# Tidying of the weight-splitting helpers on the scalar engine and of the semaphore list for the first value-weight split

A Trainium2 kernel in raw Bass, reviewed for correctness before it was run.

## The reference

~~~python
import numpy as np
import jax
import jax.numpy as jnp
def _softmax(x, axis=-1):
    return jax.nn.softmax(x, axis=axis)
def _gelu(x):
    return jax.nn.gelu(x, approximate=True)
def _silu(x):
    return jax.nn.silu(x)
def _sigmoid(x):
    return jax.nn.sigmoid(x)
def _layernorm(x, axis=-1, eps=1e-05):
    m = jnp.mean(x, axis=axis, keepdims=True)
    v = jnp.var(x, axis=axis, keepdims=True)
    return (x - m) / jnp.sqrt(v + eps)
def _scatter_add(tgt, idx, src, axis=0):
    return tgt.at[idx].add(src)
def _segment_sum(src, seg, n):
    return jax.ops.segment_sum(src, seg, n)
kernel_name = 'mk_xattn_ffn_d1_seqx_r8_51f745'
def setup_inputs(seed: int=0):
    np.random.seed(seed)
    _w = jnp.asarray
    def _rec_inputs():
        import jax
        import jax.numpy as jnp
        _rk = jax.random.key(seed)
        x = -0.0003929 + 0.9999 * jax.random.normal(jax.random.fold_in(_rk, 1), (8, 128, 512), jnp.float32)
        _lenS = 128 - jax.random.randint(jax.random.fold_in(_rk, 7), (8,), 0, max(1, 128 // 4) + 1, jnp.int32)
        _lenS2 = 128 - jax.random.randint(jax.random.fold_in(_rk, 8), (8,), 0, max(1, 128 // 4) + 1, jnp.int32)
        _ctx_4096P = jax.random.normal(jax.random.fold_in(_rk, 11), (8, 16, 512), jnp.float32)
        _ctx_4096c = jax.random.dirichlet(jax.random.fold_in(_rk, 511), 0.3 * jnp.ones((16,), jnp.float32), (8, 128))
        _ctx_4096t = jnp.einsum('bsk,bkd->bsd', _ctx_4096c, _ctx_4096P)
        _ctx_4096t = _ctx_4096t * jax.lax.rsqrt(jnp.mean(jnp.square(_ctx_4096t)) + 1e-12) * 0.953939
        ctx_4096 = 2.81802e-05 + 1.00001 * (_ctx_4096t + 0.3 * jax.random.normal(jax.random.fold_in(_rk, 611), (8, 128, 512), jnp.float32))
        return (x, ctx_4096)
    x, ctx_4096 = _rec_inputs()
    def _L0_xattn_setup():
        import jax, jax.numpy as jnp
        import numpy as np
        HID = 512
        NHEAD = 32
        NKV = 8
        HDIM = 128
        G = NHEAD // NKV
        key = jax.random.key(seed)
        ks = jax.random.split(key, 6)
        s = 0.02
        B, L = (2, 256)
        return {'query': jax.random.normal(ks[0], (B, L, HID), jnp.float32), 'kv': jax.random.normal(ks[1], (B, L, HID), jnp.float32), 'Wq': jax.random.normal(ks[2], (HID, NHEAD * HDIM), jnp.float32) * s, 'bq': jnp.zeros((NHEAD * HDIM,), jnp.float32), 'Wkv': jax.random.normal(ks[3], (HID, 2 * NKV * HDIM), jnp.float32) * s, 'bkv': jnp.zeros((2 * NKV * HDIM,), jnp.float32), 'Wo': jax.random.normal(ks[4], (NHEAD * HDIM, HID), jnp.float32) * s, 'bo': jnp.zeros((HID,), jnp.float32)}
    _L0_xattn_all = _L0_xattn_setup()
    _L0_xattn_in = {k: v for k, v in _L0_xattn_all.items() if k in ('Wq', 'bq', 'Wkv', 'bkv', 'Wo', 'bo')}
    del _L0_xattn_all
    def _L0_ffn_setup():
        import jax, jax.numpy as jnp
        import numpy as np
        SCALING = 16.0 / 8.0
        GAMMA = 1.0
        EPS = 1e-12
        key = jax.random.key(seed)
        ks = jax.random.split(key, 8)
        B, T, H, O = (4, 256, 512, 512)
        E_tot, E_act, r = (16, 4, 8)
        return {'x': jax.random.normal(ks[0], (B, T, H), jnp.float32), 'W_base': jax.random.normal(ks[1], (O, H), jnp.float32) * 0.02, 'b_base': jax.random.normal(ks[2], (O,), jnp.float32) * 0.02, 'lora_A': jax.random.normal(ks[3], (E_tot, r, H), jnp.float32) * 0.02, 'lora_B': jax.random.normal(ks[4], (E_tot, O, r), jnp.float32) * 0.02, 'router_W': jax.random.normal(ks[5], (E_tot, H), jnp.float32) * 0.02, 'router_b': jax.random.normal(ks[6], (E_tot,), jnp.float32) * 0.02, 'domain_prior': jax.random.uniform(ks[7], (E_tot,), jnp.float32), 'active': jnp.arange(E_act, dtype=jnp.int32)}
    _L0_ffn_all = _L0_ffn_setup()
    _L0_ffn_in = {k: v for k, v in _L0_ffn_all.items() if k in ('W_base', 'b_base', 'lora_A', 'lora_B', 'router_W', 'router_b', 'domain_prior', 'active')}
    del _L0_ffn_all
    return {'x': x, 'ctx_4096': ctx_4096, 'L0_xattn_Wq': _L0_xattn_in['Wq'], 'L0_xattn_bq': _L0_xattn_in['bq'], 'L0_xattn_Wkv': _L0_xattn_in['Wkv'], 'L0_xattn_bkv': _L0_xattn_in['bkv'], 'L0_xattn_Wo': _L0_xattn_in['Wo'], 'L0_xattn_bo': _L0_xattn_in['bo'], 'L0_ffn_W_base': _L0_ffn_in['W_base'], 'L0_ffn_b_base': _L0_ffn_in['b_base'], 'L0_ffn_lora_A': _L0_ffn_in['lora_A'], 'L0_ffn_lora_B': _L0_ffn_in['lora_B'], 'L0_ffn_router_W': _L0_ffn_in['router_W'], 'L0_ffn_router_b': _L0_ffn_in['router_b'], 'L0_ffn_domain_prior': _L0_ffn_in['domain_prior'], 'L0_ffn_active': _L0_ffn_in['active']}
def reference(x, ctx_4096, L0_xattn_Wq, L0_xattn_bq, L0_xattn_Wkv, L0_xattn_bkv, L0_xattn_Wo, L0_xattn_bo, L0_ffn_W_base, L0_ffn_b_base, L0_ffn_lora_A, L0_ffn_lora_B, L0_ffn_router_W, L0_ffn_router_b, L0_ffn_domain_prior, L0_ffn_active):
    import jax
    import jax.numpy as jnp
    def _L0_xattn_ref(query, kv, Wq, bq, Wkv, bkv, Wo, bo):
        import jax, jax.numpy as jnp
        import numpy as np
        HID = 512
        NHEAD = 32
        NKV = 8
        HDIM = 128
        G = NHEAD // NKV
        B, L, _ = query.shape
        Lk = kv.shape[1]
        scale = jnp.asarray(1.0 / np.sqrt(HDIM), query.dtype)
        q = (query @ Wq + bq).reshape(B, L, NKV, G, HDIM)
        k_, v_ = jnp.split(kv @ Wkv + bkv, 2, axis=-1)
        k = k_.reshape(B, Lk, NKV, HDIM)
        v = v_.reshape(B, Lk, NKV, HDIM)
        scores = jnp.einsum('blkgd,bmkd->bkglm', q, k) * scale
        attn = jax.nn.softmax(scores, axis=-1)
        o = jnp.einsum('bkglm,bmkd->blkgd', attn, v).reshape(B, L, NHEAD * HDIM)
        return o @ Wo + bo
    def _L0_ffn_ref(x, W_base, b_base, lora_A, lora_B, router_W, router_b, domain_prior, active):
        import jax, jax.numpy as jnp
        import numpy as np
        SCALING = 16.0 / 8.0
        GAMMA = 1.0
        EPS = 1e-12
        y = jnp.einsum('bth,oh->bto', x, W_base) + b_base
        A = lora_A[active]
        Bm = lora_B[active]
        z = jnp.einsum('bth,erh->bter', x, A)
        contribs = jnp.einsum('bter,eor->bteo', z, Bm) * SCALING
        logits = jnp.einsum('bth,eh->bte', x, router_W) + router_b
        logits = logits[..., active]
        prior = domain_prior[active]
        alpha = jax.nn.softmax(jnp.log(prior + EPS) + logits / GAMMA, axis=-1)
        return y + jnp.einsum('bteo,bte->bto', contribs, alpha)
    x = x + _L0_xattn_ref(_layernorm(x, axis=-1), ctx_4096, L0_xattn_Wq, L0_xattn_bq, L0_xattn_Wkv, L0_xattn_bkv, L0_xattn_Wo, L0_xattn_bo)
    x = x + _L0_ffn_ref(_layernorm(x, axis=-1), L0_ffn_W_base, L0_ffn_b_base, L0_ffn_lora_A, L0_ffn_lora_B, L0_ffn_router_W, L0_ffn_router_b, L0_ffn_domain_prior, L0_ffn_active)
    return x
_drawn_inputs = setup_inputs
def setup_inputs(seed=0):
    import zlib
    import numpy as np
    out = dict(_drawn_inputs(seed))
    spreads = {'L0_xattn_bq': (0.0, 0.8), 'L0_xattn_bkv': (0.0, 0.1), 'L0_xattn_bo': (0.0, 0.1)}
    factors = {'L0_xattn_Wq': 2.784,
     'L0_ffn_b_base': 3.373,
     'L0_ffn_router_W': 7.11,
     'L0_ffn_router_b': 200.0,
     'L0_ffn_domain_prior': 200.0}
    for name, (base, spread) in spreads.items():
        noise = np.random.default_rng([zlib.crc32(name.encode()), seed]).standard_normal(out[name].shape)
        drawn = base * np.exp(spread * noise) if base else spread * noise
        out[name] = jnp.asarray(drawn.astype(out[name].dtype))
    for name, factor in factors.items():
        out[name] = (out[name] * factor).astype(out[name].dtype)
    return out
~~~

## The kernel before

This version passed the check below.

Parts that the change does not touch are left out, as marked.

~~~python
from contextlib import ExitStack
import concourse.bass as bass
from concourse import mybir
F32 = mybir.dt.float32
F32R = mybir.dt.float32r
I32 = mybir.dt.int32
ALU = mybir.AluOpType
ACT = mybir.ActivationFunctionType
AX_X = mybir.AxisListType.X
P = 128
B = 8
HID = 512
C = HID // P
G = 8
H = 4
UNITS = G * B
PAIRS = G // 2
PU = 2 * B
HALF = B // 2 * P
E_TOT, E_ACT, RANK = 16, 4, 8
ER, JR = E_TOT * RANK, E_ACT * RANK
STACK = 3 * JR
SCALE = float(P) ** -0.5
EPS = 1e-5
PRIOR_EPS = 1e-12
LORA_SCALING = 16.0 / 8.0
PROLOGUE_JOBS = [("v", 0), ("v", 1), ("v", 2), ("v", 3), ("k", 0), ("v", 4), ("v", 5), ("v", 6),
                 ("q", 0), ("q", 1), ("q", 2), ("q", 3), ("q", 4), ("v", 7), ("q", 5)]
WARM_UP = 12
NORM_GROUPS = [(0, 2), (2, 2), (4, 4)]
KEY_SLOTS = {0: 1, 3: 2, 8: 3, 11: 4}
VALUE_SLOTS = {7 + b: b for b in range(B)}
# ... lines 33 to 45 left out
PER_PAIR = {"q": PU, "k": 4, "v": B, "a": 0, "b": 0}
# ... lines 47 to 56 left out
def check_plan():
    body = [(k, i) for w in range(PU) for k, i in slot_jobs(w, False)]
    assert len(body) % 2 == 0
    assert [(k, i - PER_PAIR[k]) for k, i in body[-2:]] == PROLOGUE_JOBS[-2:]
def build(nc, x, ctx_t, wq, wk, wv, wo, bq, bk, bv, bo, w_base, b_base, lora_a, lora_b,
# ... lines 62 to 64 left out
    with stack:
        def sb(name, shape, dt=F32):
            return stack.enter_context(nc.sbuf_tensor(name, shape, dt))
        def ps(name, shape):
            return stack.enter_context(nc.psum_tensor(name, shape, F32))
        def sem(name):
            return stack.enter_context(nc.semaphore(name))
# ... lines 72 to 74 left out
        ctx_lo = sb("ctx_lo", [P, C, B * P], F32R)
        wq_hi = sb("wq_hi", [P, H, C, P], F32R)
        wq_lo = sb("wq_lo", [P, H, C, P], F32R)
        wo_hi = sb("wo_hi", [P, H, HID], F32R)
        wo_lo = sb("wo_lo", [P, H, HID], F32R)
        wk_hi = sb("wk_hi", [P, C, P], F32R)
        wk_lo = sb("wk_lo", [P, C, P], F32R)
        wv_hi = sb("wv_hi", [P, C, 2 * P], F32R)
        wv_lo = sb("wv_lo", [P, C, 2 * P], F32R)
        raw_q = sb("raw_q", [P, 2, C, P])
        raw_o = sb("raw_o", [P, H, HID])
        raw_k = sb("raw_k", [P, C, P])
        raw_v = sb("raw_v", [P, C, 2 * P])
        k_t = sb("k_t", [P, B * P])
        v_hi = sb("v_hi", [P, B, 2 * P], F32R)
# ... lines 90 to 128 left out
        gate_bias = sb("gate_bias", [P, E_ACT])
        az = sb("az", [P, C, JR + E_ACT])
        b_stack = sb("b_stack", [STACK, HID], F32R)
        gates = sb("gates", [P, 4, E_ACT])
        g_max, g_sum, g_inv = (sb(n, [P, 1]) for n in ("g_max", "g_sum", "g_inv"))
        za = sb("za", [P, 3, E_ACT, RANK])
        za_stack = sb("za_stack", [STACK, P], F32R)
        bo_all = x2_t[:, :, :].rearrange("p c n -> p (c n)")
        ctx_raw = q_t[:, :, :].rearrange("p a n -> p (a n)").rearrange("p (b c n) -> p b c n", b=B, c=C)
        lb_raw = norm_x[:, 0, :]
        base_all = raw_k[:, :, :].rearrange("p c n -> p (c n)")
        la_raw = raw_v[:, 0:2, :].rearrange("p c n -> p (c n)")
        rw_raw = raw_v[0:E_TOT, 2:4, :].rearrange("p c n -> p (c n)")
        x2_hi = [xn_hi[:, :, i * P:(i + 1) * P] for i in range(2)]
        x2_lo = [xn_lo[:, :, i * P:(i + 1) * P] for i in range(2)]
        score_ps = ps("score_ps", [P, 2, H * P])
        pt_ps = ps("pt_ps", [P, H * P])
        att_ps = ps("att_ps", [P, H * P])
        job_ps = ps("job_ps", [P, 2, HID])
        out_ps = ps("out_ps", [P, 2, HID])
        def ffn_ps(b):
            return job_ps[:, 1, :] if b < B - 1 else att_ps[:, :]
        small_in, ffn_in, bo_in, base_in = (sem(n) for n in ("small_in", "ffn_in", "bo_in", "base_in"))
        ctx_in = [sem(f"ctx_in{b}") for b in range(B)]
        x_in = [sem(f"x_in{i}") for i in range(len(NORM_GROUPS))]
        rawq_in = [sem(f"rawq_in{i}") for i in range(2)]
        rawo_in = [sem(f"rawo_in{i}") for i in range(H)]
        rawk_in, rawv_in = sem("rawk_in"), sem("rawv_in")
        rawv_first = [sem(f"rawv_first{i}") for i in range(2)]
        ctx_hi_done = sem("ctx_hi_done")
        ctx_lo_early, ctx_lo_late = sem("ctx_lo_early"), sem("ctx_lo_late")
        wv_first = sem("wv_first")
        hi_done = {k: sem(f"w{k}_hi_done") for k in "qokv"}
        lo_done_v = [sem(f"wv_lo_first{i}") for i in range(2)]
        lo_done = {k: sem(f"w{k}_lo_done") for k in "qokv"}
        job_done = {k: sem(f"job_{k}_done") for k in "qkvab"}
        q_stored, k_stored = sem("q_stored"), sem("k_stored")
        vhi_stored, vlo_stored = sem("vhi_stored"), sem("vlo_stored")
        az_stored, bsel_stored = sem("az_stored"), sem("bsel_stored")
        scored, maxed, exped, inverted, normed = (sem(n) for n in (
            "scored", "maxed", "exped", "inverted", "normed"))
        transposed, pthi_stored, ptlo_stored = sem("transposed"), sem("pthi_stored"), sem("ptlo_stored")
        attended, othi_stored, otlo_stored = sem("attended"), sem("othi_stored"), sem("otlo_stored")
        projected, y_added = sem("projected"), sem("y_added")
        biases_picked = sem("biases_picked")
        const_done, ident_done, sel_step, bias_done = (sem(n) for n in (
            "const_done", "ident_done", "sel_step", "bias_done"))
        prior_picked, prior_logged, gate_bias_done = (sem(n) for n in (
            "prior_picked", "prior_logged", "gate_bias_done"))
        stats_done, aggr_done, eps_added, rstd_done, rows_normed = (sem(n) for n in (
            "stats_done", "aggr_done", "eps_added", "rstd_done", "rows_normed"))
        rows_turned, xhi_stored, xlo_stored = sem("rows_turned"), sem("xhi_stored"), sem("xlo_stored")
        x2t_stored, x2hi_stored, x2lo_stored = sem("x2t_stored"), sem("x2hi_stored"), sem("x2lo_stored")
        lora_in_done, gate_step, gate_exped = sem("lora_in_done"), sem("gate_step"), sem("gate_exped")
        za_turned, zat_stored = sem("za_turned"), sem("zat_stored")
        base_added, bsel_hi, za_hi = sem("base_added"), sem("bsel_hi"), sem("za_hi")
        ffn_done, out_added, out_stored = sem("ffn_done"), sem("out_added"), sem("out_stored")
        block = stack.enter_context(nc.Block())
        def stored(kind, p, index):
            s = {"q": q_stored, "k": k_stored, "v": vlo_stored, "a": az_stored, "b": bsel_stored}
            return s[kind], PER_PAIR[kind] * p + index + 1
        def over_pairs(eng, body):
            with eng.Fori(0, PAIRS - 1, 1) as p:
                body(p, False)
            body(PAIRS - 1, True)
        def ffn_batches(u):
            turn, mix = u - (UNITS - B + 1), u - (UNITS - B + 2)
            return (turn if 0 <= turn < B else None), (mix if 0 <= mix < B else None)
        ENDING = range(UNITS, UNITS + 2)
        @block.sync
        def _(sp):
            def load_q(p, n):
                s = n % 2
                sp.dma_start(raw_q[:, s, :, :], wq[PU // 2 * p + n, :, :, :]).then_inc(rawq_in[s], 16)
            def load_ctx(b):
                sp.dma_start(ctx_raw[:, b, :, :], ctx_t[b, :, :, :]).then_inc(ctx_in[b], 16)
# ... lines 205 to 207 left out
            def load_first_v(i):
                sp.dma_start(raw_v[:, 2 * i:2 * i + 2, :], wv[0, :, 2 * i:2 * i + 2, :]).then_inc(rawv_first[i], 16)
            load_first_v(0)
            load_ctx(0)
            load_first_v(1)
            for b in range(1, 4):
                load_ctx(b)
            sp.dma_start(raw_k[:, :, :], wk[0, :, :, :]).then_inc(rawk_in, 16)
            sp.dma_start(act_i[:, :], active.to_broadcast([P, E_ACT])).then_inc(small_in, 16)
            sp.dma_start(prior_in[:, 0:1], prior).then_inc(small_in, 16)
# ... lines 218 to 234 left out
            for h in range(H):
                sp.dma_start(raw_o[:, h, :], wo[h, :, :]).then_inc(rawo_in[h], 16)
            def loads(p, last):
                if last:
# ... lines 239 to 243 left out
                for odd in range(2):
                    if not (last and odd):
                        for h in range(H):
# ... lines 247 to 249 left out
                            if h == 1:
                                sp.wait_ge(lo_done["k"], 2 * p + odd + 1)
                                sp.dma_start(raw_k[:, :, :], wk[2 * p + odd + 1, :, :, :]).then_inc(rawk_in, 16)
                        if odd == 0 and not last:
                            sp.wait_ge(job_done["v"], B * (p + 1))
                            sp.dma_start(raw_v[:, :, :], wv[p + 1, :, :, :]).then_inc(rawv_in, 16)
                    for h in range(H):
                        sp.wait_ge(lo_done["o"], 8 * p + H * odd + h + 1)
                        if last and odd:
                            sp.dma_start(raw_o[:, h, :], w_base[h, :, :]).then_inc(rawo_in[h], 16)
                        else:
                            sp.dma_start(raw_o[:, h, :], wo[8 * p + H * (odd + 1) + h, :, :]).then_inc(rawo_in[h], 16)
            over_pairs(sp, loads)
            sp.wait_ge(lo_done["k"], G)
# ... lines 264 to 269 left out
        def _(pool):
# ... lines 271 to 273 left out
            nc.gpsimd.memset(prior_eps[:, :], PRIOR_EPS).then_inc(const_done, 1)
            nc.gpsimd.iota(iota_i[:, :], pattern=[[1, RANK]], base=0, channel_multiplier=-1).then_inc(const_done, 1)
            pool.wait_ge(const_done, 5)
            nc.gpsimd.affine_select(out=ident[:, :], in_=ident[:, :], compare_op=ALU.not_equal, fill=1.0,
                                    base=0, pattern=[[-1, P]], channel_multiplier=1).then_inc(ident_done, 1)
            def low(kind, p, n, dst, raw, hi):
                pool.wait_ge(hi_done[kind], p + n + 1)
                nc.gpsimd.tensor_tensor(dst, raw, hi.bitcast(F32), ALU.subtract).then_inc(lo_done[kind], 1)
            def low_q(p, n):
                h = n % H
                low("q", 8 * p, n, wq_lo[:, h, :, :], raw_q[:, n % 2, :, :], wq_hi[:, h, :, :])
            def low_o(p, n):
                h = n % H
                low("o", 8 * p, n, wo_lo[:, h, :], raw_o[:, h, :], wo_hi[:, h, :])
            def low_k(p, n):
                low("k", 2 * p, n, wk_lo[:, :, :], raw_k[:, :, :], wk_hi[:, :, :])
            def low_v(p, n):
                low("v", p - 1, n, wv_lo[:, :, :], raw_v[:, :, :], wv_hi[:, :, :])
            def power(first, count):
                nc.gpsimd.tensor_tensor(rstd[:, first:first + count], var_eps[:, first:first + count],
                                        minus_half[:, 0:count], ALU.pow).then_inc(rstd_done, 1)
            def ctx_low(b):
                pool.wait_ge(ctx_hi_done, b + 1)
                cols = slice(b * P, (b + 1) * P)
                nc.gpsimd.tensor_tensor(ctx_lo[:, :, cols], ctx_raw[:, b, :, :], ctx_hi[:, :, cols].bitcast(F32),
                                        ALU.subtract).then_inc(ctx_lo_late, 1)
            def first_power(i):
                pool.wait_ge(eps_added, i + 1)
# ... lines 302 to 324 left out
            def add_base(b):
                if b == 0:
                    pool.wait_ge(base_in, 16)
                pool.wait_ge(rows_normed, B + b + 1)
                nc.gpsimd.tensor_tensor(y[:, b, :], y[:, b, :], base_all, ALU.add).then_inc(base_added, 1)
            def lows(p, last):
                for w in range(PU):
                    odd, wg = divmod(w, B)
                    if wg < H and not (last and odd):
                        low_q(p, H * (odd + 1) + wg)
                        if wg == 1:
                            low_k(p, odd + 1)
                    if w == 4 and not last:
                        low_v(p, 1)
                    if wg == 7 and not (last and odd):
                        for h in range(H):
                            low_o(p, H * (odd + 1) + h)
                    if last and odd:
                        if wg == 1:
                            for c in range(C):
                                pool.wait_ge(hi_done["o"], H * G + c + 1)
                                nc.gpsimd.tensor_tensor(ctx_lo[:, c, 0:HID], raw_o[:, c, :],
                                                        ctx_hi[:, c, 0:HID].bitcast(F32),
                                                        ALU.subtract).then_inc(lo_done["o"], 1)
                        if wg:
                            add_base(wg - 1)
                        pool.wait_ge(eps_added, len(NORM_GROUPS) + wg + 1)
                        power(wg, 1)
                if last:
                    add_base(B - 1)
            over_pairs(pool, lows)
        @block.scalar
        def _(act):
            def high(kind, base, n, dst, raw):
                nc.scalar.activation(dst, raw, ACT.Copy).then_inc(hi_done[kind], 1)
            def high_q(p, n, first=False):
                h = n % H
                act.wait_ge(rawq_in[n % 2], 16 * (4 * p + n // 2 + 1))
                if not first:
                    act.wait_ge(job_done["q"], PU * p + B * (n // H - 1) + H + h + 1)
                high("q", 8 * p, n, wq_hi[:, h, :, :], raw_q[:, n % 2, :, :])
            def high_o(p, n, first=False):
                h = n % H
                act.wait_ge(rawo_in[h], 16 * (2 * p + n // H + 1))
                if not first:
                    act.wait_ge(projected, H * PU * p + H * B * (n // H) - H + h + 1)
                high("o", 8 * p, n, wo_hi[:, h, :], raw_o[:, h, :])
            def high_k(p, n, first=False):
                act.wait_ge(rawk_in, 16 * (2 * p + n + 1))
                if not first:
                    act.wait_ge(job_done["k"], 4 * p + 2 * n)
                high("k", 2 * p, n, wk_hi[:, :, :], raw_k[:, :, :])
            def high_v(p, n, first=False):
                act.wait_ge(rawv_in, 16 * (p + n))
                if not first:
                    act.wait_ge(job_done["v"], B * (p + n))
                high("v", p, n, wv_hi[:, :, :], raw_v[:, :, :])
            def pick_biases(p, groups, picked):
                nc.scalar.copy(pair_q[:, 0:H * groups], bias_q[:, bass.ds(8 * p, H * groups)]).then_inc(biases_picked, 1)
                nc.scalar.copy(pair_k[:, 0:groups], bias_k[:, bass.ds(2 * p, groups)]).then_inc(biases_picked, 1)
                nc.scalar.copy(pair_v[:, 0:groups], bias_v[:, bass.ds(2 * p, groups)]).then_inc(biases_picked, 1)
                act.wait_ge(biases_picked, picked)
            def store_q(bank, p, n):
                act.wait_ge(job_done["q"], PU * p + n + 1)
                head = H * (n // B) + n % H
                nc.scalar.activation(q_t[:, n % 8, :], job_ps[:, bank, :], ACT.Identity,
                                     bias=pair_q[:, head:head + 1], scale=SCALE).then_inc(q_stored, 1)
            def store_k(bank, p, n):
                half = n % 2
                act.wait_ge(job_done["k"], 4 * p + n + 1)
                nc.scalar.activation(k_t[:, half * HALF:(half + 1) * HALF], job_ps[:, bank, :], ACT.Identity,
                                     bias=pair_k[:, n // 2:n // 2 + 1]).then_inc(k_stored, 1)
            def store_v(bank, p, n):
                act.wait_ge(job_done["v"], B * p + n + 1)
                nc.scalar.activation(v_hi[:, n % B, :], job_ps[:, bank, 0:2 * P], ACT.Copy).then_inc(vhi_stored, 1)
            def store_az(bank):
                act.wait_ge(job_done["a"], 1)
                nc.scalar.activation(az[:, :, :], job_ps[:, bank, 0:C * (JR + E_ACT)].rearrange(
                    "p (c n) -> p c n", c=C), ACT.Copy).then_inc(az_stored, 1)
            def store_bsel(bank):
                act.wait_ge(job_done["b"], 1)
                nc.scalar.activation(b_stack[:, :], job_ps[0:STACK, bank, :], ACT.Copy).then_inc(bsel_hi, 1)
            def exps(u, par):
                act.wait_ge(maxed, u + 1)
                for h in range(H):
                    last = nc.scalar.activation(prob[:, par, h, :], score_ps[:, par, h * P:(h + 1) * P], ACT.Exp,
                                                bias=neg_max[:, par, h:h + 1],
                                                accum_out=exp_sum[:, par, h:h + 1])
                last.then_inc(exped, 1)
            def store_pt(t):
# ... lines 415 to 429 left out
            bank = {job: n % 2 for n, job in enumerate(PROLOGUE_JOBS)}
            def first_store(kind, index):
                {"q": store_q, "k": store_k, "v": store_v}[kind](bank[(kind, index)], 0, index)
            split_ctx(0)
            for c2 in range(0, C, 2):
                act.wait_ge(rawv_first[c2 // 2], 16)
                nc.scalar.activation(wv_hi[:, c2:c2 + 2, :], raw_v[:, c2:c2 + 2, :], ACT.Copy).then_inc(wv_first, 1)
            for b in range(1, 4):
                split_ctx(b)
# ... lines 439 to 496 left out
            def body(p, last):
# ... lines 498 to 502 left out
                for w in range(PU + (len(ENDING) if last else 0)):
# ... lines 504 to 540 left out
                    if last and w == B:
                        act.wait_ge(job_done["k"], 2 * G)
                        act.wait_ge(job_done["v"], PAIRS * B)
                        for c in range(C):
                            act.wait_ge(rawo_in[c], 16 * (G + 1))
                            nc.scalar.activation(ctx_hi[:, c, 0:HID], raw_o[:, c, :],
                                                 ACT.Copy).then_inc(hi_done["o"], 1)
            over_pairs(act, body)
        @block.vector
        def _(dve):
# ... lines 551 to 579 left out
            def ctx_low(b):
                dve.wait_ge(ctx_hi_done, b + 1)
                cols = slice(b * P, (b + 1) * P)
                nc.vector.tensor_tensor(ctx_lo[:, :, cols], ctx_raw[:, b, :, :], ctx_hi[:, :, cols].bitcast(F32),
                                        ALU.subtract).then_inc(ctx_lo_early, 1)
            def row_stats(b, count):
                for i in range(b, b + count):
# ... lines 587 to 594 left out
            def row_norm(b, powers):
                dve.wait_ge(rstd_done, powers)
                nc.vector.tensor_scalar(norm_x[:, b % 2, :], y[:, b, :], mean_var[:, b, 0:1], rstd[:, b:b + 1],
                                        ALU.subtract, ALU.mult).then_inc(rows_normed, 1)
            def x_low(b):
                dve.wait_ge(xhi_stored, b + 1)
                cols = slice(b * P, (b + 1) * P)
                nc.vector.tensor_tensor(xn_lo[:, :, cols], out_ps[:, b % 2, :].rearrange("p (c n) -> p c n", c=C),
                                        xn_hi[:, :, cols].bitcast(F32), ALU.subtract).then_inc(xlo_stored, 1)
            def v_low(bank, p, n):
                dve.wait_ge(vhi_stored, B * p + n + 1)
                nc.vector.tensor_tensor(v_lo[:, n % B, :], job_ps[:, bank, 0:2 * P],
                                        v_hi[:, n % B, :].bitcast(F32), ALU.subtract).then_inc(vlo_stored, 1)
            def maxes(u, par):
                dve.wait_ge(scored, u + 1)
                nc.vector.tensor_reduce(neg_max[:, par, :], score_ps[:, par, :].rearrange("p (h m) -> p h m", h=H),
                                        AX_X, ALU.max, negate=True).then_inc(maxed, 1)
            def pt_low(t):
                dve.wait_ge(pthi_stored, t + 1)
                nc.vector.tensor_tensor(pt_lo[:, :], pt_ps[:, :], pt_hi[:, :].bitcast(F32),
                                        ALU.subtract).then_inc(ptlo_stored, 1)
            def normalise(u, par):
                dve.wait_ge(exped, u + 1)
                nc.vector.reciprocal(inv_sum[:, par, :], exp_sum[:, par, :]).then_inc(inverted, 1)
                dve.wait_ge(inverted, u + 1)
                nc.vector.tensor_tensor(prob[:, par, :, :], prob[:, par, :, :],
                                        inv_sum[:, par, :].unsqueeze(2).to_broadcast([P, H, P]),
                                        ALU.mult).then_inc(normed, 1)
            def ot_low(t, par, group):
                dve.wait_ge(othi_stored, t + 1)
                nc.vector.scalar_tensor_tensor(ot_lo[:, par, :], att_ps[:, :], bias_v[:, bass.ds(group, 1)],
                                               ot_hi[:, par, :].bitcast(F32), ALU.add,
                                               ALU.subtract).then_inc(otlo_stored, 1)
            def add_y(u, b, par):
                dve.wait_ge(projected, H * u + H)
                nc.vector.tensor_tensor(y[:, b, :], out_ps[:, par, :], y[:, b, :], ALU.add).then_inc(y_added, 1)
            bank = {job: n % 2 for n, job in enumerate(PROLOGUE_JOBS)}
            def first_v_low(b):
                v_low(bank[("v", b)], 0, b)
            def norm_group(i):
                b, count = NORM_GROUPS[i]
                dve.wait_ge(x_in[i], 16)
                row_stats(b, count)
                row_aggr(b, count, b)
            def first_norm(b):
                if b >= 2:
                    dve.wait_ge(rows_turned, b - 1)
                row_norm(b, 1 if b < 2 else 2 if b < 4 else 3)
            ctx_low(0)
            for c in range(0, C, 2):
                dve.wait_ge(wv_first, c // 2 + 1)
                nc.vector.tensor_tensor(wv_lo[:, c:c + 2, :], raw_v[:, c:c + 2, :],
                                        wv_hi[:, c:c + 2, :].bitcast(F32), ALU.subtract).then_inc(lo_done_v[c // 2], 1)
            for b in range(1, 4):
                ctx_low(b)
            first_v_low(0)
            first_v_low(1)
            norm_group(0)
            first_v_low(2)
            first_norm(0)
            first_norm(1)
            scale_bias()
            norm_group(1)
            first_v_low(3)
            first_norm(2)
            first_norm(3)
            x_low(0)
            x_low(1)
            first_v_low(4)
            first_v_low(5)
            x_low(2)
            x_low(3)
            dve.wait_ge(x_in[2], 16)
            row_stats(4, 2)
            first_v_low(6)
            row_stats(6, 2)
            row_aggr(4, 4, 4)
            selectors()
            first_norm(4)
            first_norm(5)
            x_low(4)
            first_norm(6)
            x_low(5)
            first_norm(7)
            dve.wait_ge(prior_logged, 1)
            nc.vector.tensor_tensor(gate_bias[:, :], att_ps[:, E_ACT:2 * E_ACT], log_prior[:, :],
# ... lines 681 to 691 left out
            def x2_low(b):
                dve.wait_ge(x2hi_stored, b + 1)
                nc.vector.tensor_tensor(x2_lo[b % 2], x2_t[:, :, :], x2_hi[b % 2].bitcast(F32),
                                        ALU.subtract).then_inc(x2lo_stored, 1)
            def gate_logits(b, par):
                dve.wait_ge(lora_in_done, b + 1)
# ... lines 698 to 701 left out
            def gate_inputs(b, par):
# ... lines 703 to 711 left out
                nc.vector.tensor_tensor(za[:, :, :, :], z, alpha, ALU.mult).then_inc(gate_step, 1)
            def stack_low(dst, src, rows, hi_done_, count, done):
                dve.wait_ge(hi_done_, count)
                nc.vector.tensor_tensor(dst[rows, :], src, dst[rows, :].bitcast(F32), ALU.subtract).then_inc(done, 1)
            def za_low(b, par):
                rows = slice(2 * JR, 3 * JR)
# ... lines 718 to 721 left out
            def body(p, last):
                jobs = job_plan(last)
                for w in range(PU + (len(ENDING) if last else 0)):
# ... lines 725 to 732 left out
                    if turn is not None:
                        if turn == 0:
                            dve.wait_ge(job_done["b"], 1)
                        if turn >= 2:
                            dve.wait_ge(rows_turned, B + turn - 1)
# ... lines 738 to 774 left out
        def _(pe):
            def three(dst, terms):
                n = len(terms)
                for i, (s_hi, s_lo, m_hi, m_lo) in enumerate(terms):
                    nc.tensor.matmul(dst, s_hi, m_hi, start=(i == 0), stop=False)
                    nc.tensor.matmul(dst, s_hi, m_lo, start=False, stop=False)
                    ins = nc.tensor.matmul(dst, s_lo, m_hi, start=False, stop=(i == n - 1))
                return ins
            def job_q(bank, p, n):
                h, half = n % H, (n // H) % 2
                pe.wait_ge(lo_done["q"], 8 * p + H * (n // B) + h + 1)
                cols = slice(half * HALF, (half + 1) * HALF)
                three(job_ps[:, bank, :], [(wq_hi[:, h, c, :], wq_lo[:, h, c, :], xn_hi[:, c, cols],
                                            xn_lo[:, c, cols]) for c in range(C)]).then_inc(job_done["q"], 1)
            def job_k(bank, p, n):
                half = n % 2
                pe.wait_ge(lo_done["k"], 2 * p + n // 2 + 1)
                cols = slice(half * HALF, (half + 1) * HALF)
                three(job_ps[:, bank, :], [(wk_hi[:, c, :], wk_lo[:, c, :], ctx_hi[:, c, cols],
                                            ctx_lo[:, c, cols]) for c in range(C)]).then_inc(job_done["k"], 1)
            def job_v(bank, p, n):
                b = n % B
                if n >= B:
                    pe.wait_ge(lo_done["v"], p + n // B)
                cols = slice(b * P, (b + 1) * P)
                three(job_ps[:, bank, 0:2 * P], [(ctx_hi[:, c, cols], ctx_lo[:, c, cols], wv_hi[:, c, :],
                                                  wv_lo[:, c, :]) for c in range(C)]).then_inc(job_done["v"], 1)
            def job_a(bank, p, n):
                pe.wait_ge(ffn_in, 3 * 16)
                for c in range(C):
# ... lines 805 to 808 left out
                    ins = nc.tensor.matmul(job_ps[:, bank, at + JR:at + JR + E_ACT], rw_raw[:, cols], sel_e[:, :],
                                           start=True, stop=True)
                ins.then_inc(job_done["a"], 1)
            def job_b(bank, p, n):
                nc.tensor.matmul(job_ps[0:STACK, bank, :], sel_r[:, :, :].rearrange("p s n -> p (s n)"), lb_raw,
                                 start=True, stop=True).then_inc(job_done["b"], 1)
            run_job = {"q": job_q, "k": job_k, "v": job_v, "a": job_a, "b": job_b}
            def scores(u, v, k_index):
# ... lines 817 to 833 left out
                      ).then_inc(attended, 1)
            def project(u, w, p):
                par = w % 2
                pe.wait_ge(otlo_stored, u + 1)
                for h in range(H):
                    if h == 0 or w % B == 0:
                        pe.wait_ge(lo_done["o"], 8 * p + H * (w // B) + (h + 1 if w % B == 0 else H))
                    cols = slice(h * P, (h + 1) * P)
                    for i, (s, m) in enumerate(((ot_hi, wo_hi), (ot_hi, wo_lo), (ot_lo, wo_hi))):
                        ins = nc.tensor.matmul(out_ps[:, par, :], s[:, par, cols], m[:, h, :],
                                               start=(h == 0 and i == 0), stop=(h == H - 1 and i == 2))
                    ins.then_inc(projected, 1)
            def turn_rows(b, dst):
                for c in range(C):
                    ins = nc.tensor.transpose(dst[:, c * P:(c + 1) * P], norm_x[:, b % 2, c * P:(c + 1) * P],
                                              ident[:, :])
                ins.then_inc(rows_turned, 1)
            held = {job: (n % 2, PROLOGUE_JOBS[n - 2] if n >= 2 else None) for n, job in enumerate(PROLOGUE_JOBS)}
            def first_job(kind, index):
                bank, before = held[(kind, index)]
                if before:
                    s, count = stored(before[0], 0, before[1])
                    pe.wait_ge(s, count)
                run_job[kind](bank, 0, index)
            def first_turn(b):
                pe.wait_ge(rows_normed, b + 1)
                if b >= 2:
                    pe.wait_ge(xlo_stored, b - 1)
                turn_rows(b, out_ps[:, b % 2, :])
            pe.wait_ge(ident_done, 1)
            for _ in range(WARM_UP):
                nc.tensor.matmul(score_ps[:, 0, 0:P], ident[:, :], ident[:, :], start=True, stop=True)
            for c in range(2):
                pe.wait_ge(lo_done_v[c], 1)
            for b in range(4):
                pe.wait_ge(ctx_lo_early, b + 1)
                first_job("v", b)
            first_job("k", 0)
            first_turn(0)
            first_turn(1)
            for b in range(4, 6):
                pe.wait_ge(ctx_lo_late, b - 3)
                first_job("v", b)
            first_turn(2)
            first_turn(3)
            pe.wait_ge(ctx_lo_late, 3)
            first_job("v", 6)
            pe.wait_ge(xlo_stored, 4)
            first_job("q", 0)
            first_job("q", 1)
            first_turn(4)
            first_turn(5)
            pe.wait_ge(sel_step, 9)
            for i in range(2):
                ins = nc.tensor.matmul(att_ps[:, i * E_ACT:(i + 1) * E_ACT], prior_rows[:, i, :], sel_e[:, :],
                                       start=True, stop=True)
            ins.then_inc(prior_picked, 1)
            first_job("q", 2)
            first_turn(6)
            first_job("q", 3)
            first_turn(7)
            pe.wait_ge(q_stored, 4)
            scores(0, 0, 0)
            scores(1, 1, 0)
            pe.wait_ge(xlo_stored, 8)
            first_job("q", 4)
            pe.wait_ge(ctx_lo_late, 4)
# ... lines 901 to 905 left out
            def turn_x2(b):
# ... lines 907 to 909 left out
                else:
                    for kind, index in (("q", UNITS - 1), ("k", 2 * G - 1), ("b", 0)):
                        s, count = stored(kind, 0, index)
                        pe.wait_ge(s, count)
                turn_rows(b, job_ps[:, 0, :])
# ... lines 915 to 926 left out
            def base_high(b):
# ... lines 928 to 933 left out
                for c in range(C):
                    for m in (ctx_hi, ctx_lo):
                        nc.tensor.matmul(ffn_ps(b), x2_hi[b % 2][:, c, :], m[:, c, 0:HID],
                                         start=(c == 0 and m is ctx_hi), stop=False)
            def base_low(b):
                pe.wait_ge(x2lo_stored, b + 1)
                for c in range(C):
                    nc.tensor.matmul(ffn_ps(b), x2_lo[b % 2][:, c, :], ctx_hi[:, c, 0:HID],
                                     start=False, stop=False)
            def lora_out(b):
                pe.wait_ge(zat_stored, b + 1)
                pe.wait_ge(bsel_stored, 1)
                nc.tensor.matmul(ffn_ps(b), za_stack[:, :], b_stack[:, :], start=False,
                                 stop=True).then_inc(ffn_done, 1)
            def body(p, last):
                jobs = job_plan(last)
                for w in range(PU + (len(ENDING) if last else 0)):
# ... lines 951 to 959 left out
                    if mix is not None:
# ... lines 961 to 964 left out
                        base_low(mix)
                    for kind, index in (slot_jobs(w, last) if w < PU else []):
                        if kind == "q":
                            bank, held = jobs[(w, kind, index)]
                            s, count = stored(held[0], p, held[1])
                            pe.wait_ge(s, count)
# ... lines 971 to 979 left out
                    if w < PU:
                        pe.wait_ge(y_added, B + u - 1)
                        project(u, w, p)
                        for kind, index in slot_jobs(w, last):
                            if kind != "q":
                                bank, held = jobs[(w, kind, index)]
                                s, count = stored(held[0], p, held[1])
                                pe.wait_ge(s, count)
                                run_job[kind](bank, p, index)
                    if turn is not None:
                        lora_in(turn, (w + 1) % 2)
            over_pairs(pe, body)
def kernel(**inputs):
# ... lines 993 to 1022 left out
    for name, arr in laid.items():
        arr = np.ascontiguousarray(arr)
        arrays[f"in_{name}"] = arr
        args[name] = nc.dram_tensor(f"in_{name}", arr.shape, mybir.dt.from_np(arr.dtype), kind="ExternalInput").ap()
    args["out"] = nc.dram_tensor("out_x", (B, P, HID), F32, kind="ExternalOutput").ap()
# ... lines 1028 to 1031 left out
~~~

## The change

The kernel splits the fp32 query, key, value and output weights each into a float32r high part on the scalar engine and a low part on GpSimd or the vector engine, so that three matmuls recover fp32 accuracy. This version removes helper parameters that the bodies of `high` and its callers do not need. It also gives the pair of semaphores that guards the first value-weight low part a name that matches its semaphore names and does not resemble the `lo_done` dictionary. The instruction streams, waits and increments are meant to stay as they were.

~~~diff
--- before.py
+++ after.py
@@ -158,9 +158,9 @@
         ctx_hi_done = sem("ctx_hi_done")
         ctx_lo_early, ctx_lo_late = sem("ctx_lo_early"), sem("ctx_lo_late")
         wv_first = sem("wv_first")
         hi_done = {k: sem(f"w{k}_hi_done") for k in "qokv"}
-        lo_done_v = [sem(f"wv_lo_first{i}") for i in range(2)]
+        wv_lo_first = [sem(f"wv_lo_first{i}") for i in range(2)]
         lo_done = {k: sem(f"w{k}_lo_done") for k in "qokv"}
         job_done = {k: sem(f"job_{k}_done") for k in "qkvab"}
         q_stored, k_stored = sem("q_stored"), sem("k_stored")
         vhi_stored, vlo_stored = sem("vhi_stored"), sem("vlo_stored")
@@ -354,32 +354,31 @@
                     add_base(B - 1)
             over_pairs(pool, lows)
         @block.scalar
         def _(act):
-            def high(kind, base, n, dst, raw):
+            def high(kind, dst, raw):
                 nc.scalar.activation(dst, raw, ACT.Copy).then_inc(hi_done[kind], 1)
             def high_q(p, n, first=False):
                 h = n % H
                 act.wait_ge(rawq_in[n % 2], 16 * (4 * p + n // 2 + 1))
                 if not first:
                     act.wait_ge(job_done["q"], PU * p + B * (n // H - 1) + H + h + 1)
-                high("q", 8 * p, n, wq_hi[:, h, :, :], raw_q[:, n % 2, :, :])
+                high("q", wq_hi[:, h, :, :], raw_q[:, n % 2, :, :])
             def high_o(p, n, first=False):
                 h = n % H
                 act.wait_ge(rawo_in[h], 16 * (2 * p + n // H + 1))
                 if not first:
                     act.wait_ge(projected, H * PU * p + H * B * (n // H) - H + h + 1)
-                high("o", 8 * p, n, wo_hi[:, h, :], raw_o[:, h, :])
+                high("o", wo_hi[:, h, :], raw_o[:, h, :])
             def high_k(p, n, first=False):
                 act.wait_ge(rawk_in, 16 * (2 * p + n + 1))
                 if not first:
                     act.wait_ge(job_done["k"], 4 * p + 2 * n)
-                high("k", 2 * p, n, wk_hi[:, :, :], raw_k[:, :, :])
-            def high_v(p, n, first=False):
+                high("k", wk_hi[:, :, :], raw_k[:, :, :])
+            def high_v(p, n):
                 act.wait_ge(rawv_in, 16 * (p + n))
-                if not first:
-                    act.wait_ge(job_done["v"], B * (p + n))
-                high("v", p, n, wv_hi[:, :, :], raw_v[:, :, :])
+                act.wait_ge(job_done["v"], B * (p + n))
+                high("v", wv_hi[:, :, :], raw_v[:, :, :])
             def pick_biases(p, groups, picked):
                 nc.scalar.copy(pair_q[:, 0:H * groups], bias_q[:, bass.ds(8 * p, H * groups)]).then_inc(biases_picked, 1)
                 nc.scalar.copy(pair_k[:, 0:groups], bias_k[:, bass.ds(2 * p, groups)]).then_inc(biases_picked, 1)
                 nc.scalar.copy(pair_v[:, 0:groups], bias_v[:, bass.ds(2 * p, groups)]).then_inc(biases_picked, 1)
@@ -643,9 +642,9 @@
             ctx_low(0)
             for c in range(0, C, 2):
                 dve.wait_ge(wv_first, c // 2 + 1)
                 nc.vector.tensor_tensor(wv_lo[:, c:c + 2, :], raw_v[:, c:c + 2, :],
-                                        wv_hi[:, c:c + 2, :].bitcast(F32), ALU.subtract).then_inc(lo_done_v[c // 2], 1)
+                                        wv_hi[:, c:c + 2, :].bitcast(F32), ALU.subtract).then_inc(wv_lo_first[c // 2], 1)
             for b in range(1, 4):
                 ctx_low(b)
             first_v_low(0)
             first_v_low(1)
@@ -863,9 +862,9 @@
             pe.wait_ge(ident_done, 1)
             for _ in range(WARM_UP):
                 nc.tensor.matmul(score_ps[:, 0, 0:P], ident[:, :], ident[:, :], start=True, stop=True)
             for c in range(2):
-                pe.wait_ge(lo_done_v[c], 1)
+                pe.wait_ge(wv_lo_first[c], 1)
             for b in range(4):
                 pe.wait_ge(ctx_lo_early, b + 1)
                 first_job("v", b)
             first_job("k", 0)
~~~

## The check

The check is the build for the chip, then a run in the instruction-level simulator with its race detector on. The run must end, and the outputs must be finite and agree with the reference within bounds. The ways it can end:

A. it passes
B. a data race: two accesses to the same memory (SBUF, PSUM or DRAM) that nothing orders, a PSUM bank conflict among them
C. a semaphore race: a wait that different increments can meet, or an increment or clear that is not ordered with a wait and can change what the wait sees
D. deadlock or hang: instructions wait on each other for ever, whether the build finds the cycle, the simulator stops, or the run times out
E. NaN or inf turns up in an output or on the way
F. wrong values: finite, but they differ from the reference by more than the check allows
G. a read of memory that was never written or still holds another tile's data, or an access out of bounds
H. the build refuses the kernel: no space, an operand or instruction that the hardware rules do not allow, or a check of the builder such as low-precision accumulation
I. the chip stops the program with an error

## The review, before the run

The version before passed, so the question is whether the emitted program differs, or whether a Python name or signature no longer resolves.

**Renamed semaphore list.** `wv_lo_first = [sem(f"wv_lo_first{i}") ...]` stands at the same place in the allocation order, with the same two semaphore names.
- The producer is the vector loop `for c in range(0, C, 2)`. With C = 4 it runs for c = 0 and 2 and increments `wv_lo_first[c // 2]`, indices 0 and 1, once each.
- The consumer is `for c in range(2): pe.wait_ge(wv_lo_first[c], 1)`. Both indices are met by exactly one increment.
- Both users shown are renamed along with the definition. The new name collides with nothing visible: `wv_first`, `wv_lo` and `lo_done` are distinct.

**Reuse of `raw_v`, which rests on that list.** SP reloads `raw_v` after `sp.wait_ge(job_done["v"], B * (p + 1))`.
- In pair 0 that is 8 jobs. PE starts the first only after both `wv_lo_first` waits, and the vector engine has by then waited on `wv_first`.
- Both readers of the first `raw_v` contents are therefore ordered before the overwrite, as before.

**`high(kind, dst, raw)`.** The old body used neither `base` nor `n`; it emitted one `activation` and one increment of `hi_done[kind]`. The four visible callers (`high_q`, `high_o`, `high_k`, `high_v`) all pass three arguments now, in the order destination then source. The dtypes and shapes are the same expressions as before.

**`hi_done` counts.**
- For q, the prologue gives 4 increments and pair 0 gives n = 4..11. `low_q` waits for 8p + n + 1, which is 5 to 12 in pair 0 and 13 at the start of pair 1. This is consistent.
- For k, `low_k(p, odd + 1)` waits for 2p + n + 1, one increment per group. This is unchanged.
- For o, the `w_base` split at `last and w == B` increments `hi_done["o"]` directly, without `high`, and GpSimd waits for `H * G + c + 1`. This is untouched.

**`high_v(p, n)`.** Both waits are now unconditional, which equals the old default `first=False`.
- With n = 1, the wait on `rawv_in` is 16(p + 1), which SP's one load per non-last pair supplies: 16, 32, 48.
- The wait on `job_done["v"]` is 8(p + 1), the same count SP needed before its load. PE reaches it without needing the new weights, so no cycle appears.
- `low_v(p, 1)` waits for `hi_done["v"]` at p + 1, and PE's `job_v` waits for `lo_done["v"]` at p + 1 for the next pair's jobs. Each of the three trips increments once.

**Could a prologue call need `first` on `high_v`?** The first value weights go through `rawv_first` and an explicit `activation` that increments `wv_first`, not through `high_v`. A call with p = 0, n = 0 would wait for `rawv_in` at 0 and guard nothing, and it would shift the `hi_done["v"]` counts that `low_v` uses. So the dropped parameter had no sensible caller. `first` stays on `high_q`, `high_o` and `high_k`, where the prologue needs it.

**Other memory, PSUM and numerics.** No tensor, bank, matmul flag, loop bound or operand changes. PSUM accumulation groups, slot reuse of `job_ps` and `out_ps`, initialisation and the three-term precision are as in the passing version.

**Least trusted place.** The scalar engine's omitted prologue and loop body deserve the least trust. A leftover `high(...)` call with five arguments, a `high_v(..., first=...)` call, or a stray `lo_done_v` there or in another omitted part would stop construction with a Python error. Those parts are marked as untouched, and the visible structure gives each helper's role without such a call.

Chances: A 96%, B 0.5%, C 0.5%, D 0.5%, E 0.2%, F 0.5%, G 0.3%, H 1.3%, I 0.2%.

Forecast: A

## The result

The version passed the check.

## Why

Before and after both pass, and the diff explains why: it changes Python names and signatures, and no instruction, wait count or increment shown differs.

**The renamed pair of semaphores.** The list is still built from `sem(f"wv_lo_first{i}") for i in range(2)`, at the same place in the allocation order.
- The vector loop `for c in range(0, C, 2)` runs for c = 0 and 2 with C = 4. It increments `wv_lo_first[c // 2]`, so indices 0 and 1 get one increment each.
- PE waits `pe.wait_ge(wv_lo_first[c], 1)` for c = 0 and 1 before its first "v" job. Each wait can be met by one increment only.
- Increments with `wv_lo_first[c]` would have gone out of the list at c = 2. Waiting on `lo_done["v"]` instead would have hung, because GpSimd first increments it for the second set of value weights, which needs PE's first eight "v" jobs. Both are not run.

**`raw_v` and `wv_hi` under reuse.** In trip p, SP waits `job_done["v"]` at 8(p + 1) before it reloads `raw_v`.
- At p = 0 that means all eight prologue "v" jobs are done. They follow PE's waits on both `wv_lo_first` entries, so the vector subtraction, which had itself waited on `wv_first`, has finished reading.
- `high_v` with n = 1 waits `rawv_in` at 16(p + 1), then `job_done["v"]` at 8(p + 1). The load waited for the same job count, so the second wait adds no new dependency and cannot close a cycle.
- The unconditional wait is what the old default `first=False` emitted.

**Counts of `hi_done["v"]`.** `low_v(p, 1)` calls `low("v", p - 1, n, ...)`, which waits for (p − 1) + 1 + 1 = p + 1. One `high_v` per trip that is not last meets 1, 2 and 3.
- The first value weights are split by explicit activations that increment `wv_first`, so they do not shift this count.
- Had they gone through `high_v(0, 0)`, both its waits would have been for 0, and `hi_done["v"]` would have stood at 1 early. GpSimd could then have subtracted before the new `wv_hi` was written. This is not run.

**The shortened `high`.** The old body never read `base` or `n`; it emitted one activation and one increment. All four callers now pass kind, destination and source.
- A caller left with five arguments would have stopped construction with a Python error. Destination and source exchanged would have overwritten the raw weights. Both are not run.
- The count for q still fits: `low_q` waits for 8p + n + 1, that is 5 to 12 in pair 0 and from 13 in pair 1, after four prologue increments.

**What the evidence does not settle.** The pass does not compare the two instruction streams; that they are equal is concluded from the diff. It also does not show that every wait is necessary, since `high_v`'s second wait is already implied by the load.

## On a chip

No chip run is shown. The Trainium skill's page "DMA: Bandwidth & Descriptors" says that two DMAs in flight on one semaphore can satisfy a wait before the first has landed; by the code, `rawv_in` avoids this, because each reload waits for the jobs that used the previous one. The real timing of the engines, of which the skill's SBUF page says that GpSimd and the vector engine can block each other on their shared port, remains untested.

## The review in hindsight

The forecast was right, and two steps decided it. One was that the old `high` body read neither `base` nor `n`. The other was that the old default `first=False` already emitted the wait that is now unconditional. The review then checked one way in which dropping `first` could matter, a `high_v` call at p = 0 and n = 0, and found that the first value weights use `wv_first` instead.

It also followed the renamed list to both ends, with one increment per index, and through to the reuse of `raw_v`.

One sentence is looser than the rest: "`first` stays on `high_q`, `high_o` and `high_k`, where the prologue needs it." At p = 0 and n = 0, `high_k` would wait for 0, so there the parameter only saves an empty wait. For `high_q` and `high_o` with p = 0 and n = 0 to 3, the count is h − 3, that is −3 to 0. There `first` avoids waits at zero or below rather than a missing order. How the builder treats a negative count is not run. The forecast did not rest on that sentence.

## What to carry to other kernels

When a change drops a parameter from a helper that emits instructions, check whether the body read it, which branch its default took, and whether any caller passed another value. Then compute the waits at the first call's indices and see whether a prologue call would shift a counted semaphore. When a semaphore list is renamed, follow each index from its increment to its wait, and check the buffer reuse that rests on it.
